# A change to a kernel

A Trainium2 kernel in Tile. Each change is traced through the code before it is run; then its result is given, and at the end why.

## The inputs

From the reference program:

~~~python
kernel_name = 'mk_macaron_d2_jaxref_r8_38b5b1'
~~~

The reference program's inputs, by name, type and shape:

~~~text
L0_attn_x: float32 [8, 256, 128]
L0_attn_w_q: float32 [128, 128]
L0_attn_w_k: float32 [128, 128]
L0_attn_w_v: float32 [128, 128]
L0_attn_w_o: float32 [128, 128]
L0_ffn_W_in: float32 [128, 128]
L0_ffn_in_norm_w: float32 [128]
L0_ffn_Wr: float32 [8, 128]
L0_ffn_expert_bias: float32 [8]
L0_ffn_Wg: float32 [8, 512, 128]
L0_ffn_Wu: float32 [8, 512, 128]
L0_ffn_Wd: float32 [8, 128, 512]
L0_ffn_enorm_w: float32 [8, 128]
L0_ffn_out_norm_w: float32 [128]
L0_ffn_W_out: float32 [128, 128]
L1_attn_W_uv: float32 [128, 256]
L1_attn_W_o: float32 [128, 128]
L1_attn_rpe_in_w: float32 [1, 32]
L1_attn_rpe_hid_w: float32 [3, 32, 32]
L1_attn_rpe_ln_g: float32 [3, 32]
L1_attn_rpe_ln_b: float32 [3, 32]
L1_attn_rpe_out_w: float32 [32, 128]
L1_attn_decay_gamma: float32 [128]
L1_ffn_W_r: float32 [128, 128]
L1_ffn_W_k: float32 [128, 128]
L1_ffn_W_v: float32 [128, 128]
L1_ffn_mu_r: float32 [128]
L1_ffn_mu_k: float32 [128]
~~~

## The kernel

This version passes the check below. Parts that the changes do not touch are left out, as marked.

~~~python
from contextlib import ExitStack
from functools import partial
import concourse.bass as bass
import concourse.tile as tile
from concourse import mybir
from concourse.bass import ts
from concourse.masks import make_identity
from concourse._compat import with_exitstack
F32 = mybir.dt.float32
AF = mybir.ActivationFunctionType
ALU = mybir.AluOpType
AX = mybir.AxisListType
PSUM = bass.MemoryType.PSUM
P = 128
B, S, D = 8, 256, 128
NCH = 4
TPC = 4
CT = TPC * P
H, HD = 16, 8
E, DFF = 8, 512
NFC = DFF // P
FEAT, LAYERS = 32, 3
RMS_EPS = 1.1920928955078125e-07
LN_EPS = 1e-05
GAMMA_LOW = 0.99
BIG = 1e30
I32 = mybir.dt.int32
NTOK = B * S
ROW = D + 1
TT = 256
# ... lines 31 to 34 left out
EARLY = (0, 2), (2, 2), (4, 4), (8, 4), (12, 4)
LATE = (0, 4), (4, 4), (8, 4), (12, 2), (14, 2)
WALL = 3 * DFF + D
@with_exitstack
def macaron_kernel(ctx: ExitStack, tc: tile.TileContext, a: dict, out: bass.AP):
    nc = tc.nc
    const = ctx.enter_context(tc.tile_pool(name="const", bufs=1))
    resid = ctx.enter_context(tc.tile_pool(name="resid", bufs=1))
    norm = ctx.enter_context(tc.tile_pool(name="norm", bufs=2))
    small = ctx.enter_context(tc.tile_pool(name="small", bufs=4))
    xntp = ctx.enter_context(tc.tile_pool(name="xntp", bufs=4))
    banks = ctx.enter_context(ExitStack())
    psum = banks.enter_context(tc.tile_pool(name="psum", bufs=1, space=PSUM))
    turn = {"bank": 0, "pair": 0, "side": ("sa",)}
    def bank(name, tag=None):
        if tag is None or tag == "side":
            tags = ("sa", "sb", "px", "py", "pz") if tag is None else turn["side"]
            tag = tags[turn["bank"] % len(tags)]
            turn["bank"] += 1
        if tag[0] == "p":
            return bank_pair(name, tag)[:, 0, :]
        return psum.tile([P, 512], F32, tag=tag, name=name)
# ... lines 57 to 60 left out
        return psum.tile([P, 2, 512], F32, tag=tag, name=name)
    ident = const.tile([P, P], F32, tag="ident", name="ident")
# ... lines 63 to 65 left out
    mhalf = const.tile([P, 1], F32, tag="mhalf", name="mhalf")
# ... lines 67 to 71 left out
    xs = [resid.tile([P, TPC, D], F32, tag=f"x{c}", name=f"x{c}") for c in range(NCH)]
    def load_x(c):
        nc.sync.dma_start(xs[c], x_src[:, ts(c, TPC), :])
    def pack(name, widths, rows=P):
        t = const.tile([rows, sum(widths)], F32, tag=name, name=name)
        nc.sync.dma_start(t, a[name])
        cuts, o = [], 0
        for w in widths:
            cuts.append(t[:, o : o + w])
            o += w
        return cuts
    load_x(0)
    win, wr_t, inw, eb, tri, slot, base, order, tokid = pack(
        "pack1", [D, E, 1, E, P, 2, E, E, NCH * TPC * 2]
    )
    tokid = tokid.rearrange("p (t k) -> p t k", k=2).bitcast(I32)
    for c in range(1, NCH):
        load_x(c)
    ones = const.tile([P, P], F32, tag="ones", name="ones")
    nc.vector.memset(ones, 1.0)
    zero = const.tile([P, 2 * ROW], F32, tag="zero", name="zero")
    nc.vector.memset(zero, 0.0)
    warm = const.tile([P, 1], F32, tag="warm", name="warm")
# ... lines 95 to 102 stand in the diff
    rpe_hid, rpe_out = pack("pack4", [LAYERS * FEAT, D], rows=FEAT)
    rpe_hid = rpe_hid.rearrange("p (l f) -> p l f", l=LAYERS)
    wq_t, wk_t, wv_t, wo_t, decay, dft, idft, rw_r, rw_k, rw_v, mu_r, mu_k, w_uv, w_go = pack(
        "pack5", [D, D, D, D, D, 2 * 512, 4 * S, D, D, D, 1, 1, 2 * D, D]
    )
    dft = dft.rearrange("p (i f) -> p i f", i=2)
# ... lines 109 to 111 left out
    def fold_mu():
        for dst, src in ((om_r, mu_r), (om_k, mu_k)):
            nc.vector.tensor_scalar(dst, src, -1.0, 1.0, ALU.mult, ALU.add)
    def power_of(out, base, exponent):
        tc.keep_in_program_order(nc.gpsimd.tensor_tensor(out, base, exponent, ALU.pow))
    def bc_last(ap, n):
        return ap.unsqueeze(len(ap.shape)).to_broadcast([*ap.shape, n])
    def inv_rms(src, dst, name, eps=rms_eps):
        n = src.shape[1]
        sq = norm.tile([P, n, D], F32, tag="sq", name=f"sq_{name}")
        nc.scalar.activation(sq, src, AF.Square)
# ... lines 123 to 128 stand in the diff
    def filter_pieces():
        st = {}
        def first():
            st["h"] = rpe.tile([P, 2, FEAT], F32, tag="h", name="rpe_h0")
            for i in range(2):
                nc.scalar.activation(st["h"][:, i, :], rpe_in, AF.Silu, scale=idx_col[:, i : i + 1])
        def normed(l):
            h = st["h"]
            bs = rpe.tile([P, 2, 6], F32, tag="st", name=f"rpe_st{l}")
            mv = rpe.tile([P, 2, 2], F32, tag="mv", name=f"rpe_mv{l}")
            for i in range(2):
                nc.vector.bn_stats(bs[:, i, :], h[:, i, :])
            for i in range(2):
                nc.vector.bn_aggr(mv[:, i, :], bs[:, i, :])
            rs = rpe.tile([P, 2], F32, tag="rs", name=f"rpe_rs{l}")
            nc.vector.tensor_scalar(rs, mv[:, :, 1], LN_EPS, None, ALU.add)
            power_of(rs, rs, mhalf.to_broadcast([P, 2]))
            st["mv"], st["rs"] = mv, rs
        def scaled(l):
            h, mv, rs = st["h"], st["mv"], st["rs"]
            hn = rpe.tile([P, 2, FEAT], F32, tag="hn", name=f"rpe_hn{l}")
            for i in range(2):
                nc.vector.tensor_scalar(
                    hn[:, i, :], h[:, i, :], mv[:, i, 0:1], rs[:, i : i + 1], ALU.subtract, ALU.mult
                )
            row = [P, 2, FEAT]
            nc.vector.tensor_mul(hn, hn, rpe_g[:, l : l + 1, :].to_broadcast(row))
            nc.vector.tensor_add(hn, hn, rpe_b[:, l : l + 1, :].to_broadcast(row))
            st["hn"] = hn
        def turned(name):
            src = st["hn"]
            pt = bank(f"prpe_{name}", "sa")[0:FEAT, 0:S]
# ... lines 161 to 171 left out
        def last():
            pp = bank("prt", "sa")[:, 0 : 2 * D].rearrange("p (i d) -> p i d", i=2)
# ... lines 174 to 176 left out
        pieces = [first]
# ... lines 178 to 185 left out
    def decay_pieces():
        st = {}
        def base_():
            st["lg"] = rpe.tile([P, D], F32, tag="lg", name="lg")
            nc.scalar.activation(st["lg"], decay, AF.Tanh, scale=0.5)
            half = 0.5 * (1.0 - GAMMA_LOW)
            nc.vector.tensor_scalar(st["lg"], st["lg"], half, GAMMA_LOW + half, ALU.mult, ALU.add)
# ... lines 193 to 218 left out
    wout_o = const.tile([P, D], F32, tag="wout_o", name="wout_o")
# ... lines 220 to 231 left out
    def dispatch(f, i, parts, mp):
        t0, nt = parts[i]
        n = f"f{f}_{i}"
        st = {}
        x = xs[t0 // TPC][:, t0 % TPC : t0 % TPC + nt, :]
        hrow = hrows[t0 // TPC][:, t0 % TPC : t0 % TPC + nt]
        slots = slice(t0, t0 + nt)
        def turned():
            pt = bank(f"pxt_{n}", "sa")
            for t in range(nt):
                nc.tensor.transpose(pt[:, ts(t, P)], x[:, t, :], ident)
            st["xt"] = xntp.tile([P, CT], F32, tag="xnt", name=f"xnt_{n}")
            nc.scalar.copy(st["xt"][:, 0 : nt * P], pt[:, 0 : nt * P])
            st["u"] = mp.tile([P, TPC, D + E], F32, tag="u", name=f"u_{n}")[:, 0:nt]
            st["ss"] = small.tile([P, nt], F32, tag="ss", name=f"ss_{n}")
        def measured():
            bs = small.tile([P, nt, 6], F32, tag="ast", name=f"ast_{n}")
            mv = small.tile([P, nt, 2], F32, tag="amv", name=f"amv_{n}")
# ... lines 250 to 255 left out
        def product(i):
            if 2 * i >= nt:
                return
            pp = bank(f"pin_{n}_{i}", "sa" if f else None)[:, 0 : 2 * (D + E)]
            pp = pp.rearrange("p (j d) -> p j d", j=2)
            for j in range(2):
                nc.tensor.matmul(
                    pp[:, j, :], st["xt"][:, ts(2 * i + j, P)], win_r, start=True, stop=True
                )
            u = st["u"][:, 2 * i : 2 * i + 2]
            nc.scalar.copy(u, pp)
            sq = norm.tile([P, 2, D], F32, tag="sq", name=f"sqin_{n}_{i}")
            for j in range(2):
                t = 2 * i + j
                nc.scalar.activation(
                    sq[:, j], u[:, j, 0:D], AF.Square, accum_out=st["ss"][:, t : t + 1]
                )
        def normed():
            ri = small.tile([P, nt], F32, tag="ri", name=f"ri_{n}")
            nc.vector.scalar_tensor_tensor(ri, st["ss"], 1.0 / D, st["z"], ALU.mult, ALU.add)
            if f == 0:
                nc.scalar.activation(ri, ri, AF.Sqrt)
                nc.vector.reciprocal(ri, ri)
# ... lines 279 to 289 stand in the diff
                st["lb"] = small.tile(sh, F32, tag="lb", name=f"lb_{n}")
                nc.vector.tensor_add(st["lb"], st["lg"], eb.unsqueeze(1).to_broadcast(sh))
                st["one"] = small.tile([P, nt, 2, E], F32, tag="one", name=f"one_{n}")
            lb, one = st["lb"], st["one"]
            mx = small.tile([P, nt], F32, tag=f"mx{k}", name=f"mx{k}_{n}")
            nc.vector.tensor_reduce(mx, lb, AX.X, ALU.max)
            eq = small.tile(sh, F32, tag=f"eq{k}", name=f"eq{k}_{n}")
            nc.vector.tensor_tensor(eq, lb, bc_last(mx, E), ALU.is_equal)
            nc.vector.tensor_mul(eq, eq, order.unsqueeze(1).to_broadcast(sh))
            nc.vector.tensor_reduce(mx, eq, AX.X, ALU.max)
            nc.vector.tensor_tensor(one[:, :, k, :], eq, bc_last(mx, E), ALU.is_equal)
            if k == 0:
                nc.vector.scalar_tensor_tensor(lb, one[:, :, 0, :], -BIG, lb, ALU.mult, ALU.add)
            else:
                st["mask"] = small.tile(sh, F32, tag="mask", name=f"mask_{n}")
                nc.vector.tensor_add(st["mask"], one[:, :, 0, :], one[:, :, 1, :])
        def places():
            sh, sh2 = [P, nt, E], [P, nt, 2, E]
            one, mask = st["one"], st["mask"]
            pr = bank(f"prank_{n}", "sa" if f else "sb")[:, 0 : nt * E].rearrange("p (t e) -> p t e", t=nt)
# ... lines 310 to 324 left out
            both = small.tile(sh2, F32, tag="both", name=f"both_{n}")
            nc.vector.tensor_mul(both, st["lg"].unsqueeze(2).to_broadcast(sh2), one)
            nc.vector.tensor_reduce(lsel[:, slots, :], both, AX.X, ALU.add)
            at = small.tile(sh, F32, tag="at_row", name=f"at_row_{n}")
            nc.vector.tensor_add(at, pr, base.unsqueeze(1).to_broadcast(sh))
            nc.vector.tensor_mul(both, at.unsqueeze(2).to_broadcast(sh2), one)
            pos = small.tile([P, nt, 2], F32, tag="pos", name=f"pos_{n}")
            nc.vector.tensor_reduce(pos, both, AX.X, ALU.add)
            st["posi"] = small.tile([P, nt, 2], I32, tag="posi", name=f"posi_{n}")
            nc.vector.tensor_copy(st["posi"], pos)
        def rows(ts_=range(nt)):
            for t in ts_:
                for k in range(2):
                    ins = nc.gpsimd.indirect_dma_start(
                        out=hs,
                        out_offset=bass.IndirectOffsetOnAxis(ap=st["posi"][:, t, k : k + 1], axis=0),
                        in_=hrow[:, t, k, :],
                        in_offset=None,
                    )
                    tc.declare_no_dep(ins.ins, group=f"hs{f}", reason="rows of their own")
# ... lines 345 to 351 stand in the diff
        pc = bank(f"pcnt_{f}", "sb")[:, 0:E]
        nc.tensor.matmul(pc, ones, macc[:, len(parts), :], start=True, stop=True)
        cnt = t_([P, E], "cnt")
        nc.vector.tensor_copy(cnt, pc)
        first = t_([P, E], "first", I32)
        nc.vector.tensor_tensor(first, pc, base, ALU.add)
        zeros(f, first)
        over = t_([P, E, E], "over")
        nc.vector.tensor_tensor(over, bc_last(cnt, E), thr, ALU.is_gt)
        nt = t_([P, E], "nt")
        nc.vector.tensor_reduce(nt, over, AX.X, ALU.add)
        nc.vector.tensor_mul(over, nt.unsqueeze(1).to_broadcast([P, E, E]), upto)
        cum = t_([P, E], "cum")
        nc.vector.tensor_reduce(cum, over, AX.X, ALU.add)
        sh = [P, NT, E]
        le = t_(sh, "le")
        nc.vector.tensor_tensor(le, cum.unsqueeze(1).to_broadcast(sh), tof, ALU.is_le)
        et = t_([P, NT], "et")
        nc.vector.tensor_reduce(et, le, AX.X, ALU.add)
        nc.vector.tensor_mul(le, le, nt.unsqueeze(1).to_broadcast(sh))
# ... lines 372 to 407 left out
        g = mp.tile([P, NCH * TPC, 2], F32, tag="gates", name=f"gates_{f}", bufs=1)
# ... lines 409 to 416 left out
    def experts(f, tab, far, y2, mp, pieces):
# ... lines 418 to 429 left out
        def turn_rows(t):
            n = f"f{f}_{t}"
            pt = bank(f"pht_{n}", "sa")[:, 0:TT]
            for s in range(2):
                nc.tensor.transpose(pt[:, ts(s, P)], hst[t][:, s, 0:D], ident)
            ht[t] = mp.tile([P, TT], F32, tag="ht", name=f"ht_{n}", bufs=2)
            nc.vector.tensor_scalar(ht[t], pt, inw, None, ALU.mult)
# ... lines 437 to 453 left out
        def down(t):
# ... lines 455 to 466 left out
            sq = mp.tile([P, 2, D], F32, tag="ysq", name=f"ysq_{n}", bufs=2)
# ... lines 468 to 475 left out
            for s in range(2):
                ins = nc.gpsimd.indirect_dma_start(
# ... lines 478 to 481 left out
                    bounds_check=2 * NTOK - 1,
                    oob_is_err=False,
                )
                tc.declare_no_dep(ins.ins, group=f"y2{f}", reason="rows of their own")
                tc.add_to_no_dep_group(f"y2{f}", ins.ins)
# ... lines 487 to 489 left out
        turn_rows(0)
        for t in range(NT):
            sg = gate(t)
            if t + 1 < NT:
                turn_rows(t + 1)
            up(t, sg)
            if t < len(pieces):
                pieces[t]()
            if t > 0:
                down(t - 1)
            if t + 3 < NT:
# ... lines 501 to 561 stand in the diff
        n = len(chunks[0])
        for s in range(lag * (len(chunks) - 1) + n):
            for c, stages in enumerate(chunks):
                if 0 <= s - lag * c < n:
                    stages[s - lag * c]()
    def run_experts(f, parts, y2, gp, pieces):
        with tc.tile_pool(name=f"moe{f}", bufs=2, reuse_waits="tile") as mp:
            tab, far = table(f, parts, gp)
            gates = weigh_up(f, gp) if f else None
            experts(f, tab, far, y2, mp, pieces)
        return gates or weigh_up(f, gp)
    def heads(hp):
        qks = [hp.tile([P, 2, 4, CT], F32, tag=f"qk{i}", name=f"qk{i}") for i in range(2)]
        qs, ks = [t[:, 0] for t in qks], [t[:, 1] for t in qks]
        vs = [hp.tile([P, TPC, H, 32], F32, tag=f"v{i}", name=f"v{i}") for i in range(2)]
        ms = [hp.tile([P, 2, H, 32], F32, tag=f"m{i}", name=f"m{i}") for i in range(2)]
        def constant_pieces():
            def lanes(t):
                tc.keep_in_program_order(nc.gpsimd.memset(t, 0.0))
                for gp in range(2):
                    col = (HD + 1) * gp + HD
                    ones_col = t[:, :, ts(gp, H // 2), col : col + 1]
# ... lines 584 to 586 left out
            def ones_row(t):
                row = onehot.unsqueeze(2).to_broadcast([P, 4, CT])
                tc.keep_in_program_order(nc.gpsimd.tensor_copy(t, row))
            return (
                [partial(lanes, t) for t in vs]
                + [partial(clear, t) for t in (*ms, *qs)]
                + [partial(ones_row, t) for t in ks]
            )
# ... lines 595 to 648 stand in the diff
                        for g2 in range(2):
                            nc.tensor.transpose(pt[:, ts(2 * i + g2, P)], osbs[b][:, g2, ts(i, P)], ident)
                    pt = pt.rearrange("p (n e) -> p n e", e=32)
                    pt = pt[:, :, 0 : 2 * (HD + 1)].rearrange("p n (k d) -> p n k d", k=2)
                    ccs[b] = a2.tile([P, H, 2, HD], F32, tag="cc", name=f"cc_{b}")
                    rc = small.tile([P, H, 2], F32, tag="rc", name=f"rc_{b}")
                    nc.vector.reciprocal(rc, pt[:, :, :, HD])
                    nc.vector.tensor_mul(ccs[b], pt[:, :, :, 0:HD], bc_last(rc, HD))
                def turn_heads(b):
                    pc = bank(f"pcc_{b}", "sa")[:, 0:S]
                    for i in range(2):
                        rows = ccs[b][:, ts(i, H // 2)].rearrange("p n k d -> p (n k d)")
                        nc.tensor.transpose(pc[:, ts(i, P)], rows, ident)
                    cts[b] = a2.tile([P, S], F32, tag="ct", name=f"ct_{b}")
                    nc.scalar.copy(cts[b], pc)
                def out_heads(b):
                    pp = bank(f"pwo_{b}", "sa")[:, 0:S].rearrange("p (i d) -> p i d", i=2)
                    for i in range(2):
                        nc.tensor.matmul(pp[:, i, :], cts[b][:, ts(i, P)], wo_t, start=True, stop=True)
                    x = xs[b // 2][:, (b % 2) * 2 : (b % 2) * 2 + 2, :]
                    nc.vector.tensor_add(x, pp, x)
# ... lines 670 to 674 left out
                def scores(s, jp):
                    b, g, c, col = place(s)
# ... lines 677 to 687 left out
                def weights(s, jp):
                    b, g, c, col = place(s)
# ... lines 690 to 705 left out
                def top(s, jp, sc):
                    b, g, _, _ = place(s)
# ... lines 708 to 710 left out
                def turn_top(s):
                    b, g, c, col = place(s)
                    pt = bank_pair(f"pmt_{s}", "py")[:, 0, 0:S]
# ... lines 714 to 721 left out
                    tops[s] = qa
                def power(s, jp, sc):
                    es = a2.tile([P, 2, 2, S], F32, tag="es", name=f"es_{s}_{jp}", bufs=4)
                    nc.scalar.activation(es, sc, AF.Exp, scale=scale)
                    ess[s, jp] = es
                def average(s):
                    b, g, c, _ = place(s)
                    if g == 0:
                        average.po = bank(f"po_{b}", "sb").rearrange("p (g s) -> p g s", g=2)
                    po = average.po[:, g // 2, :]
                    for i in range(2):
                        for j in range(4):
                            nc.tensor.matmul(
                                po[32 * j : 32 * j + 32, :],
                                vs[c][:, (b % 2) * 2 + i, (g % 2) * (H // 2) + (g // 2) * 4 + j, :],
                                ess[s, j // 2][:, j % 2, i, :],
                                start=(g % 2 == 0 and i == 0),
                                stop=(g % 2 == 1 and i == 1),
                            )
                    if g == 3:
                        osbs[b] = a2.tile([P, 2, S], F32, tag="osb", name=f"osb_{b}")
# ... lines 743 to 749 stand in the diff
                    o = 8 * c
# ... lines 751 to 803 stand in the diff
                    step()
# ... lines 805 to 810 stand in the diff
                    new, old, older = s < last, 1 <= s <= last, 2 <= s <= last + 1
                    two = []
                    if older:
                        two.append(weights(s - 2, 1))
                    if new:
                        two.append(scores(s, 0))
                    side_by_side(*two)
                    if older:
                        power(s - 2, 1, two[0][0])
                    if old:
                        turn_top(s - 1)
                    for step in first[s]:
                        step()
                    if new:
                        top(s, 0, two[-1][0])
                    two = []
                    if old:
                        two.append(weights(s - 1, 0))
                    if new:
                        two.append(scores(s, 1))
                    side_by_side(*two)
# ... lines 832 to 840 left out
    def tail(gates, y2):
        with (
            tc.tile_pool(name="work", bufs=1, reuse_waits="tile") as wp,
            tc.tile_pool(name="banks", bufs=1, space=PSUM, reuse_waits="tile") as bp,
        ):
            def work(c, tag, name, shape=(P, TPC, D)):
                return wp.tile(list(shape), F32, tag=f"{tag}{c}", name=f"{name}_{c}")
            def half(c, tag, name):
# ... lines 849 to 851 left out
            def normed(c, n):
                st = {}
                def sums():
                    x = xs[c]
                    bs = small.tile([P, TPC, 6], F32, tag="ast", name=f"bs_{n}_{c}")
                    mv = small.tile([P, TPC, 2], F32, tag="amv", name=f"mv_{n}_{c}")
# ... lines 858 to 861 left out
                    rs = small.tile([P, TPC], F32, tag="ars", name=f"rs_{n}_{c}")
# ... lines 863 to 865 left out
                def rows():
                    off = small.tile([P, TPC], F32, tag="off", name=f"off_{n}_{c}")
# ... lines 868 to 871 left out
                    for t in range(TPC):
                        nc.scalar.activation(
# ... lines 874 to 876 left out
                            bias=off[:, t : t + 1],
                            scale=st["rs"][:, t : t + 1],
                        )
                def turned():
                    st["pt"] = half(c, "a", f"pt_{n}")
                    for t in range(TPC):
                        nc.tensor.transpose(st["pt"][:, ts(t, P)], st["xn"][:, t, :], ident)
# ... lines 884 to 887 left out
            def channel_mix(c, n):
                st, steps = normed(c, n)
                def mixed():
                    pt = st["pt"].rearrange("p (b s) -> p b s", b=2)
# ... lines 892 to 912 left out
                def values():
                    st["pv"] = tokens(half(c, "b", f"pkv_{n}"))
                    project(st["pv"], st["ka"], rw_v)
                def update():
                    th, x = st["th"], xs[c]
                    nc.vector.scalar_tensor_tensor(th, th, 1.0, st["pv"], ALU.add, ALU.mult)
                    nc.vector.scalar_tensor_tensor(x, th, 0.25, x, ALU.mult, ALU.add)
                return [*steps, mixed, keys, receptance, values, update]
            def gated_conv(c):
# ... lines 922 to 926 left out
                def values():
                    pv = tokens(half(c, "b", "pgv"))
                    project(pv, st["xt"], w_uv[:, D : 2 * D])
                    st["v"] = work(c, "D", "gv", seqs)
                    nc.scalar.activation(
                        st["v"].rearrange("p i b d -> p b i d"),
                        pv.rearrange("p (b i) d -> p b i d", b=2),
                        AF.Silu,
                    )
                def gates():
                    pu = half(c, "a", "pgu")
                    nc.tensor.matmul(pu, w_uv[:, 0:D], st["xt"], start=True, stop=True)
# ... lines 939 to 963 left out
                def back():
# ... lines 965 to 978 left out
                def update():
# ... lines 980 to 982 left out
                return [
# ... lines 984 to 992 left out
                    back,
                    gated,
                    update,
                ]
            def store(c):
                nc.sync.dma_start(out_dst[:, ts(c, TPC), :], xs[c])
            rest = [combine(1, c, gates, y2, wp, partial(work, c), partial(half, c)) for c in range(NCH)]
            for c in range(NCH):
                rest[c][0]()
            stagger(
                [
                    [
                        *rest[c][1:],
                        *channel_mix(c, "m0"),
                        *gated_conv(c),
                        *channel_mix(c, "m1"),
                        partial(store, c),
                    ]
                    for c in range(NCH)
# ... lines 1012 to 1028 stand in the diff
        with tc.tile_pool(name="rows0", bufs=2) as gp:
            stagger([dispatch(0, i, EARLY, gp) for i in range(len(EARLY))], 4)
            decays = decay_pieces()
            decays[0]()
            early = filter_pieces()
            with tc.tile_pool(name="heads", bufs=1, reuse_waits="tile") as hp:
                constant_pieces, attention = heads(hp)
                idle = [fold_out, fold_mu, *constant_pieces()]
                idle += [lambda: None] * (len(early) - len(idle))
                gates = run_experts(0, EARLY, y2s[0], gp, [both(*two) for two in zip(early, idle)])
                mixed = combined(0, gates, y2s[0], gp)
                attention(mixed, [dispatch(1, i, LATE, gp) for i in range(len(LATE))], decays[1:])
            gates = run_experts(1, LATE, y2s[1], gp, [])
            banks.close()
            tail(gates, y2s[1])
def _constants():
    import numpy as np
    t = np.arange(S)[:, None]
    angle = np.pi * ((2 * np.arange(S)[None, :] + 1) * t % 1024) / 512.0
# ... lines 1048 to 1062 left out
    onehot = np.zeros((P, 1))
    onehot[HD::32] = 1.0
    return {
        "tri": p < p.T,
        "slot": np.concatenate([p, p + P], axis=1),
        "base": np.tile(REGION * e + 1, (P, 1)),
        "order": np.tile(E - e, (P, 1)),
        "tokid": tokid.view(np.float32),
        "tabc": np.tile(table, (P, 1)),
        "dft": dft.reshape(2, P, 512).transpose(1, 0, 2).reshape(P, -1),
# ... lines 1073 to 1078 stand in the diff
    import concourse.bacc as bacc
    from concourse.bass_utils import run_bass_kernel_spmd
    i = {k: np.asarray(v) for k, v in inputs.items()}
    wd = i["L0_ffn_Wd"].reshape(E, D, NFC, P)
    c = _constants()
    def heads(w):
        return w.reshape(4, 4, HD, D).transpose(3, 1, 0, 2).reshape(D, D)
    def rows(v):
# ... lines 1087 to 1089 left out
    def col(v):
        return v.reshape(P, 1)
    laid = {
        "x": i["L0_attn_x"],
        "pack1": side_by_side(
            i["L0_ffn_W_in"],
            i["L0_ffn_Wr"].T,
            col(i["L0_ffn_in_norm_w"]),
            rows(i["L0_ffn_expert_bias"]),
            c["tri"],
            c["slot"],
            c["base"],
            c["order"],
            c["tokid"],
        ),
        "pack2": c["tabc"].astype(np.float32),
# ... lines 1106 to 1111 stand in the diff
            col(i["L0_ffn_out_norm_w"]),
            i["L0_ffn_W_out"].T,
        ),
        "pack4": side_by_side(
            i["L1_attn_rpe_hid_w"].transpose(1, 0, 2).reshape(FEAT, -1), i["L1_attn_rpe_out_w"]
        ),
        "pack5": side_by_side(
            heads(i["L0_attn_w_q"]),
            heads(i["L0_attn_w_k"]),
            i["L0_attn_w_v"].reshape(2, 2, 4, HD, D).transpose(4, 1, 0, 2, 3).reshape(D, D),
            i["L0_attn_w_o"].reshape(D, 2, 2, 4, HD).transpose(1, 3, 2, 4, 0).reshape(D, D),
            rows(i["L1_attn_decay_gamma"]),
# ... lines 1124 to 1128 left out
            col(i["L1_ffn_mu_r"]),
            col(i["L1_ffn_mu_k"]),
# ... lines 1131 to 1155 left out
~~~

## The check

Each version is built for the chip and then run in the instruction-level simulator with its race detector on. The run must end, and the outputs must be finite and agree with the reference within bounds. A version can fail by a data race, a semaphore race, a deadlock, NaN or inf, wrong values, a read of memory that it has not written, or a refusal by the build. The simulator fills memory that was never written with NaN and refuses most reads of bytes that still belong to an earlier tile. Tile gives a tile its slot at its first write; tiles of one tag take their slots in the order in which the code first writes them, while other ready work may be reordered; a deadlock over slots is found when the kernel is built.

## Change 1, to the kernel above

~~~diff
--- before.py
+++ after.py
@@ -95,8 +95,8 @@
     nc.scalar.activation(warm, rms_eps, AF.Sqrt)
     hs = tc.dram_tile([HS_ROWS, ROW], F32, name="hs")
     (tabc,) = pack("pack2", [2 * E * E + 2 * NT * E + NT])
-    idx_col, onehot, rpe_in, rpe_g, rpe_b, onw, wout_t = pack(
-        "pack3", [2, 1, FEAT, LAYERS * FEAT, LAYERS * FEAT, 1, D]
+    idx_col, onehot, lanes8, rpe_in, rpe_g, rpe_b, onw, wout_t = pack(
+        "pack3", [2, 1, 1, FEAT, LAYERS * FEAT, LAYERS * FEAT, 1, D]
     )
     rpe_g = rpe_g.rearrange("p (l f) -> p l f", l=LAYERS)
     rpe_b = rpe_b.rearrange("p (l f) -> p l f", l=LAYERS)
@@ -123,6 +123,11 @@
         nc.vector.tensor_reduce(dst, sq, AX.X, ALU.add)
         nc.scalar.activation(dst, dst, AF.Sqrt, bias=eps, scale=1.0 / D)
         nc.vector.reciprocal(dst, dst)
+    def both(*pieces):
+        def run():
+            for piece in pieces:
+                piece()
+        return run
     tf = const.tile([P, 4, D], F32, tag="tf", name="tf")
     filt = const.tile([P, 2, D], F32, tag="filt", name="filt")
     rpe = ctx.enter_context(tc.tile_pool(name="rpe", bufs=2))
@@ -279,11 +284,14 @@
                 nc.vector.tensor_copy(hrow[:, :, :, D].bitcast(I32), tokid[:, slots])
             else:
                 power_of(ri, ri, mhalf.to_broadcast([P, nt]))
+            st["ri"] = ri
+        def logits():
             st["lg"] = small.tile([P, nt, E], F32, tag="lg", name=f"lg_{n}")
-            nc.vector.tensor_mul(st["lg"], st["u"][:, :, D : D + E], bc_last(ri, E))
-            for t in range(nt):
+            nc.vector.tensor_mul(st["lg"], st["u"][:, :, D : D + E], bc_last(st["ri"], E))
+        def scaled(ts_=range(nt)):
+            for t in ts_:
                 u = st["u"][:, t, 0:D].unsqueeze(1).to_broadcast([P, 2, D])
-                nc.scalar.activation(hrow[:, t, :, 0:D], u, AF.Copy, scale=ri[:, t : t + 1])
+                nc.scalar.activation(hrow[:, t, :, 0:D], u, AF.Copy, scale=st["ri"][:, t : t + 1])
         def choice(k):
             sh = [P, nt, E]
             if k == 0:
@@ -345,7 +353,9 @@
                     tc.add_to_no_dep_group(f"hs{f}", ins.ins)
                     tc.keep_in_program_order(ins)
         halves, choices = ([partial(p, i) for i in range(2)] for p in (product, choice))
-        return turned, *halves, measured, normed, *choices, places, rows
+        if f == 0:
+            return turned, *halves, measured, both(normed, logits, scaled), *choices, places, rows
+        return turned, *halves, measured, normed, logits, scaled, *choices, places, rows
     def table(f, parts, mp):
         def t_(shape, name, dt=F32):
             return mp.tile(shape, dt, tag=f"tab_{name}", name=f"tab_{name}_{f}", bufs=1)
@@ -501,61 +511,65 @@
                 fetch_rows(t + 3)
                 fetch_weights(t + 3)
         down(NT - 1)
-    def combine(f, c, gates, y2, mp, work=None, half=None):
-        n = f"f{f}_{c}"
-        st = {}
-        work = work or (lambda tag, name: norm.tile([P, TPC, D], F32, tag={"A": "acc", "B": "at", "C": "sq"}[tag], name=f"{name}_{n}"))
+    def combine(f, c, gates, y2, mp, work=None, half=None, tiles=(0, TPC), st=None):
+        t0, nt = tiles
+        n = f"f{f}_{c}_{t0}"
+        here, own = slice(t0, t0 + nt), range(nt)
+        st = {} if st is None else st
+        def work_(tag, name):
+            tag = {"A": "acc", "B": "at", "C": "sq"}[tag]
+            return norm.tile([P, TPC, D], F32, tag=tag, name=f"{name}_{n}")
+        work = work or work_
         half = half or (lambda tag, name: bank(f"{name}_{n}", "side"))
+        my = {}
         def fetch():
-            st["y"] = mp.tile([P, 2, TPC, ROW], F32, tag="y", name=f"y_{n}", bufs=4 if f else 2)
+            if "y" not in st:
+                st["y"] = mp.tile([P, 2, TPC, ROW], F32, tag="y", name=f"y_{n}", bufs=4 if f else 2)
             for k in range(2):
-                r = k * NTOK + c * CT
-                nc.sync.dma_start(st["y"][:, k], y2[r : r + CT, :].rearrange("(t p) c -> p t c", p=P))
+                r = k * NTOK + c * CT + t0 * P
+                src = y2[r : r + nt * P, :].rearrange("(t p) c -> p t c", p=P)
+                nc.sync.dma_start(st["y"][:, k, here], src)
         def sums():
-            y = st["y"]
-            st["cf"] = small.tile([P, 2, TPC], F32, tag="cf", name=f"cf_{n}")
-            nc.vector.tensor_scalar(st["cf"], y[:, :, :, D], 1.0 / D, RMS_EPS, ALU.mult, ALU.add)
-            half = mhalf.unsqueeze(2).to_broadcast([P, 2, TPC])
-            power_of(st["cf"], st["cf"], half)
+            my["cf"] = small.tile([P, 2, nt], F32, tag="cf", name=f"cf_{n}")
+            y = st["y"][:, :, here, D]
+            nc.vector.tensor_scalar(my["cf"], y, 1.0 / D, RMS_EPS, ALU.mult, ALU.add)
+            power_of(my["cf"], my["cf"], mhalf.unsqueeze(2).to_broadcast([P, 2, nt]))
         def added():
-            y, cf = st["y"], st["cf"]
-            nc.vector.tensor_mul(cf, cf, gates[:, ts(c, TPC), :].rearrange("p t k -> p k t"))
+            y, cf = st["y"][:, :, here], my["cf"]
+            at = slice(c * TPC + t0, c * TPC + t0 + nt)
+            nc.vector.tensor_mul(cf, cf, gates[:, at, :].rearrange("p t k -> p k t"))
             acc = work("A", "acc")
-            for t in range(TPC):
-                scale = cf[:, 0, t : t + 1]
-                if f:
-                    nc.scalar.activation(acc[:, t], y[:, 0, t, 0:D], AF.Copy, scale=scale)
-                else:
-                    nc.vector.tensor_scalar(acc[:, t], y[:, 0, t, 0:D], scale, None, ALU.mult)
-            for t in range(TPC):
+            for t in own:
+                nc.scalar.activation(acc[:, t], y[:, 0, t, 0:D], AF.Copy, scale=cf[:, 0, t : t + 1])
+            for t in own:
                 nc.vector.scalar_tensor_tensor(
                     acc[:, t], y[:, 1, t, 0:D], cf[:, 1, t : t + 1], acc[:, t], ALU.mult, ALU.add
                 )
-            st["acc"] = acc
+            my["acc"] = acc
         def turned():
-            acc = st["acc"]
+            acc = my["acc"]
             pt = half("a", "pan")
-            for t in range(TPC):
+            for t in own:
                 nc.tensor.transpose(pt[:, ts(t, P)], acc[:, t, :], ident)
-            st["at"] = work("B", "at").rearrange("p t d -> p (t d)")
-            nc.scalar.copy(st["at"], pt)
-            st["ss"] = small.tile([P, TPC], F32, tag="ss", name=f"oss_{n}")
+            my["at"] = work("B", "at").rearrange("p t d -> p (t d)")
+            nc.scalar.copy(my["at"][:, 0 : nt * P], pt[:, 0 : nt * P])
+            my["ss"] = small.tile([P, nt], F32, tag="ss", name=f"oss_{n}")
             sq = work("C", "osq")
-            for t in range(TPC):
-                nc.scalar.activation(sq[:, t], acc[:, t], AF.Square, accum_out=st["ss"][:, t : t + 1])
+            for t in own:
+                nc.scalar.activation(sq[:, t], acc[:, t], AF.Square, accum_out=my["ss"][:, t : t + 1])
         def produced():
-            ri = small.tile([P, TPC], F32, tag="ri", name=f"ori_{n}")
-            nc.vector.tensor_scalar(ri, st["ss"], 1.0 / D, RMS_EPS, ALU.mult, ALU.add)
-            power_of(ri, ri, mhalf.to_broadcast([P, TPC]))
+            ri = small.tile([P, nt], F32, tag="ri", name=f"ori_{n}")
+            nc.vector.tensor_scalar(ri, my["ss"], 1.0 / D, RMS_EPS, ALU.mult, ALU.add)
+            power_of(ri, ri, mhalf.to_broadcast([P, nt]))
             pp = half("b", "pout").rearrange("p (t d) -> p t d", t=TPC)
-            for t in range(TPC):
-                nc.tensor.matmul(pp[:, t, :], st["at"][:, ts(t, P)], wout_o, start=True, stop=True)
-            st["ri"], st["pp"] = ri, pp
+            for t in own:
+                nc.tensor.matmul(pp[:, t, :], my["at"][:, ts(t, P)], wout_o, start=True, stop=True)
+            my["ri"], my["pp"] = ri, pp
         def update():
-            x = xs[c]
-            for t in range(TPC):
+            x = xs[c][:, here]
+            for t in own:
                 nc.vector.scalar_tensor_tensor(
-                    x[:, t], st["pp"][:, t], st["ri"][:, t : t + 1], x[:, t], ALU.mult, ALU.add
+                    x[:, t], my["pp"][:, t], my["ri"][:, t : t + 1], x[:, t], ALU.mult, ALU.add
                 )
         return fetch, sums, added, turned, produced, update
     def stagger(chunks, lag):
@@ -595,54 +609,83 @@
         def attention(mixing, leaving, filter_ends):
             scale = HD**-0.5
             with tc.tile_pool(name="at2", bufs=2, reuse_waits="tile") as a2:
-                lns, normed, flat, qkc, osbs, ccs, cts, ess, tops = ({} for _ in range(9))
-                def norm_sums(c):
-                    x = xs[c]
-                    st = small.tile([P, TPC, 6], F32, tag="ast", name=f"ast_{c}")
-                    mv = small.tile([P, TPC, 2], F32, tag="amv", name=f"amv_{c}")
-                    for t in range(TPC):
-                        nc.vector.bn_stats(st[:, t, :], x[:, t, :])
-                    for t in range(TPC):
+                lns, normed, flat, osbs, ccs, cts, ess, tops = ({} for _ in range(8))
+                def norm_sums(c, tiles=(0, TPC)):
+                    t0, nt = tiles
+                    st = small.tile([P, nt, 6], F32, tag="ast", name=f"ast_{c}_{t0}")
+                    mv = small.tile([P, nt, 2], F32, tag="amv", name=f"amv_{c}_{t0}")
+                    for t in range(nt):
+                        nc.vector.bn_stats(st[:, t, :], xs[c][:, t0 + t, :])
+                    for t in range(nt):
                         nc.vector.bn_aggr(mv[:, t, :], st[:, t, :])
-                    rs = small.tile([P, TPC], F32, tag="ars", name=f"ars_{c}")
+                    rs = small.tile([P, nt], F32, tag="ars", name=f"ars_{c}_{t0}")
                     nc.vector.tensor_scalar(rs, mv[:, :, 1], LN_EPS, None, ALU.add)
-                    power_of(rs, rs, mhalf.to_broadcast([P, TPC]))
-                    lns[c] = mv, rs
-                def norm_rows(c):
-                    mv, rs = lns[c]
-                    xn = norm.tile([P, TPC, D], F32, tag="xn", name=f"xn_a_{c}")
-                    for t in range(TPC):
-                        nc.vector.tensor_scalar(
-                            xn[:, t, :], xs[c][:, t, :], mv[:, t, 0:1], rs[:, t : t + 1], ALU.subtract, ALU.mult
+                    power_of(rs, rs, mhalf.to_broadcast([P, nt]))
+                    lns[c, t0] = mv, rs
+                def norm_rows(c, tiles=(0, TPC)):
+                    t0, nt = tiles
+                    mv, rs = lns[c, t0]
+                    off = small.tile([P, nt], F32, tag="off", name=f"off_{c}_{t0}")
+                    nc.vector.scalar_tensor_tensor(off, mv[:, :, 0], -1.0, rs, ALU.mult, ALU.mult)
+                    xn = norm.tile([P, TPC, D], F32, tag="xn", name=f"xn_a_{c}_{t0}")
+                    for t in range(nt):
+                        nc.scalar.activation(
+                            xn[:, t, :],
+                            xs[c][:, t0 + t, :],
+                            AF.Identity,
+                            bias=off[:, t : t + 1],
+                            scale=rs[:, t : t + 1],
                         )
-                    normed[c] = xn
-                def turn_rows(c):
-                    pt = bank(f"pxn_a_{c}", "side")
-                    for t in range(TPC):
-                        nc.tensor.transpose(pt[:, ts(t, P)], normed[c][:, t, :], ident)
-                    xt = xntp.tile([P, CT], F32, tag="xnt", name=f"xnt_a_{c}")
-                    nc.scalar.copy(xt, pt)
-                    flat[c] = xt
-                def to_heads(c, i):
-                    pp = bank(f"pqk_{c}_{i}", "side")
-                    nc.tensor.matmul(pp, (wq_t, wk_t)[i], flat[c], start=True, stop=True)
-                    if i == 0:
-                        qkc[c] = a2.tile([P, 2, CT], F32, tag="qkc", name=f"qkc_{c}")
-                    nc.scalar.copy(qkc[c][:, i], pp)
-                    if i == 1:
-                        there = tc.dram_tile([P, 2, CT], F32, name=f"heads{c}")
-                        nc.sync.dma_start(there, qkc[c])
-                        back = there.rearrange("(j g d) i s -> j d i g s", j=4, g=4)
-                        for j in range(4):
-                            nc.sync.dma_start(qks[c % 2][32 * j : 32 * j + HD], back[j])
-                def values(c):
-                    pv = bank(f"pv_{c}", "side").rearrange("p (t d) -> p t d", t=TPC)
-                    for t in range(TPC):
-                        nc.tensor.matmul(pv[:, t, :], flat[c][:, ts(t, P)], wv_t, start=True, stop=True)
+                    normed[c, t0] = xn
+                def turn_rows(c, tiles=(0, TPC)):
+                    t0, nt = tiles
+                    pt = bank(f"pxn_a_{c}_{t0}", "side")
+                    for t in range(nt):
+                        nc.tensor.transpose(pt[:, ts(t, P)], normed[c, t0][:, t, :], ident)
+                    xt = xntp.tile([P, CT], F32, tag="xnt", name=f"xnt_a_{c}_{t0}")
+                    nc.scalar.copy(xt[:, 0 : nt * P], pt[:, 0 : nt * P])
+                    flat[c, t0] = xt
+                def to_heads(c, tiles=(0, TPC)):
+                    t0, nt = tiles
+                    m = nt * P
+                    both = a2.tile([P, 2, CT], F32, tag="qkc", name=f"qkc_{c}_{t0}")[:, :, 0:m]
+                    if 2 * m <= 512:
+                        pp = bank(f"pqk_{c}_{t0}", "side").rearrange("p (i s) -> p i s", i=2)
+                    for i in range(2):
+                        if 2 * m > 512:
+                            pp = bank(f"pqk_{c}_{t0}_{i}", "side").unsqueeze(1)
+                        out = pp[:, i % pp.shape[1], :]
+                        nc.tensor.matmul(out, (wq_t, wk_t)[i], flat[c, t0][:, 0:m], start=True, stop=True)
+                        if 2 * m > 512:
+                            nc.scalar.copy(both[:, i], out)
+                    if 2 * m <= 512:
+                        nc.scalar.copy(both, pp)
+                    there = tc.dram_tile([P, 2, m], F32, name=f"heads{c}_{t0}")
+                    nc.sync.dma_start(there, both)
+                    back = there.rearrange("(j g d) i s -> j d i g s", j=4, g=4)
+                    for j in range(4):
+                        nc.sync.dma_start(
+                            qks[c % 2][32 * j : 32 * j + HD, :, :, t0 * P : t0 * P + m], back[j]
+                        )
+                def heads_of_first(g):
+                    m = P - HD * g
+                    pp = bank(f"pqk1_{g}", "side").rearrange("p (i s) -> p i s", i=2)
+                    for i in range(2):
+                        w = (wq_t, wk_t)[i][:, HD * g : P]
+                        nc.tensor.matmul(pp[0:m, i, :], w, flat[0, 0][:, 0:S], start=True, stop=True)
+                    nc.vector.tensor_scalar(
+                        ks[0][0:m, g, 0:S], pp[0:m, 1, :], lanes8[0:m], onehot[0:m], ALU.mult, ALU.add
+                    )
+                    nc.scalar.activation(qs[0][0:m, g, 0:S], pp[0:m, 0, :], AF.Copy, scale=lanes8[0:m])
+                def values(c, tiles=(0, TPC)):
+                    t0, nt = tiles
+                    pv = bank(f"pv_{c}_{t0}", "side").rearrange("p (t d) -> p t d", t=TPC)[:, 0:nt]
+                    for t in range(nt):
+                        nc.tensor.matmul(pv[:, t, :], flat[c, t0][:, ts(t, P)], wv_t, start=True, stop=True)
                     pv = pv.rearrange("p t (h d) -> p t h d", h=H)
                     for gp in range(2):
                         col, h = (HD + 1) * gp, ts(gp, H // 2)
-                        nc.scalar.copy(vs[c % 2][:, :, h, col : col + HD], pv[:, :, h, :])
+                        nc.scalar.copy(vs[c % 2][:, t0 : t0 + nt, h, col : col + HD], pv[:, :, h, :])
                 def turn_back(b):
                     pt = bank(f"pot_{b}", "sa")
                     for i in range(2):
@@ -743,7 +786,7 @@
                         nc.scalar.copy(osbs[b], average.po)
                 last = 4 * B
                 first, second = ({s: [] for s in range(last + 8)} for _ in range(2))
-                def at(s, one, two, *more):
+                def at(s, one, two=None, *more):
                     first[s] += [one] if one else []
                     second[s] += [p for p in (two, *more) if p]
                 for c in range(NCH):
@@ -751,53 +794,76 @@
                     b = 2 * c
                     at(o + 6, partial(turn_back, b), partial(turn_heads, b))
                     at(o + 7, partial(out_heads, b), None)
-                    at(o + 10, partial(turn_back, b + 1), partial(turn_heads, b + 1))
-                    at(o + 11, partial(out_heads, b + 1), None)
-                    turned, half0, half1, measured, normed_, choice0, choice1, places, rows = leaving[c]
+                    if c < NCH - 1:
+                        at(o + 10, None, partial(turn_back, b + 1), partial(turn_heads, b + 1))
+                        at(o + 11, partial(out_heads, b + 1), None)
+                    turned, half0, half1, measured, normed_, logits, scaled, *choices, places, rows = leaving[c]
                     if c < NCH - 2:
+                        n = c + 1
                         at(o + 12, None, turned)
-                        at(o + 13, None, half0, measured)
-                        at(o + 15, None, half1)
-                        at(o + 16, None, None, normed_)
-                        at(o + 18, None, choice0)
-                        at(o + 19, None, choice1)
-                        at(o + 20, None, None, places)
+                        at(o + 13, None, half0)
+                        at(o + 14, half1, measured)
+                        at(o + 15, None, normed_)
+                        at(o + 16, None, logits)
+                        at(o + 17, None, choices[0], partial(scaled, [0, 1]))
+                        at(o + 19, None, partial(scaled, [2, 3]))
+                        at(o + (20 if n < NCH - 2 else 18), None, choices[1])
+                        at(o + (21 if n < NCH - 2 else 19), None, places)
                         for i in range(TPC):
-                            at(o + 21 + i, None, partial(rows, [i]))
+                            at(o + (21 if n < NCH - 2 else 20) + i, None, partial(rows, [i]))
                     elif c == NCH - 2:
-                        at(o + 12, turned, half0, measured)
-                        at(o + 13, half1, None, normed_)
-                        at(o + 14, None, choice0)
-                        at(o + 15, None, choice1, places, rows)
+                        at(o + 12, None, turned)
+                        at(o + 13, half0, half1, measured)
+                        at(o + 14, normed_)
+                        at(o + 15, logits, choices[0])
+                        at(o + 16, choices[1], scaled)
+                        at(o + 17, places, rows)
                     else:
-                        at(o + 8, turned, half0, half1, measured)
-                        at(o + 9, normed_, choice0)
-                        at(o + 10, None, choice1, places, rows)
-                        turned, half0, half1, measured, normed_, choice0, choice1, places, rows = leaving[NCH]
-                        at(o + 12, turned, half0, half1, measured)
-                        at(o + 13, normed_, choice0, choice1, places, rows)
-                    if 1 <= c < NCH - 1:
+                        at(o + 8, turned, half0, half1, measured, normed_)
+                        at(o + 9, logits, scaled, choices[0])
+                        t2, h20, h21, measured2, normed2, logits2, scaled2, *choices2, places2, rows2 = leaving[NCH]
+                        at(
+                            o + 10,
+                            partial(turn_back, b + 1),
+                            choices[1],
+                            partial(turn_heads, b + 1),
+                            partial(out_heads, b + 1),
+                            t2,
+                            measured2,
+                            places,
+                            h20,
+                            rows,
+                            h21,
+                            normed2,
+                            logits2,
+                            scaled2,
+                            *choices2,
+                            places2,
+                            rows2,
+                        )
+                    if c < NCH - 1:
                         n = c + 1
-                        sums, added, turned, produced, update = mixing[n]
-                        at(o - 2, None, None, sums)
-                        at(o - 1, None, None, added)
-                        at(o, turned, produced)
-                        at(o + 1, update, partial(norm_sums, n))
-                        at(o + 2, None, partial(norm_rows, n))
-                        at(o + 3, None, partial(turn_rows, n))
-                        at(o + 4, partial(to_heads, n, 0), partial(to_heads, n, 1))
-                        at(o + 5, partial(values, n), None)
+                        sums, added, turned, produced, update = mixing[n + 1]
+                        at(o - 1 if c else 0, sums if not c else None, sums if c else None)
+                        at(o, None, added)
+                        at(o + 1, turned, produced)
+                        at(o + 2, update)
+                        at(o + 3, None, partial(norm_sums, n))
+                        at(o + 4, None, partial(norm_rows, n))
+                        at(o + 5, partial(turn_rows, n), partial(to_heads, n))
+                        at(o + 6, None, partial(values, n))
                 turn["side"] = ("sa", "px", "py", "pz")
                 for step in filter_ends:
                     step()
+                seqs = (0, 2), (2, 2)
                 ahead = [
                     [
-                        *mixing[c],
-                        *(partial(step, c) for step in (norm_sums, norm_rows, turn_rows)),
-                        *(partial(to_heads, c, i) for i in range(2)),
-                        partial(values, c),
+                        *mixing[i],
+                        *(partial(step, 0, seqs[i]) for step in (norm_sums, norm_rows, turn_rows)),
+                        partial(heads_of_first, 0) if i == 0 else partial(to_heads, 0, seqs[i]),
+                        partial(values, 0, seqs[i]),
                     ]
-                    for c in range(2)
+                    for i in range(2)
                 ]
                 lag = 2
                 for i, step in enumerate(ahead[0]):
@@ -805,6 +871,8 @@
                     if i >= lag:
                         ahead[1][i - lag]()
                 turn["side"] = ("sa",)
+                for g in range(1, 4):
+                    at(g - 1, partial(heads_of_first, g), None)
                 for i, step in enumerate(ahead[1][-lag:]):
                     at(i, step, None)
                 for s in range(last + 8):
@@ -1012,17 +1080,16 @@
                 ],
                 3,
             )
-    def both(*pieces):
-        def run():
-            for piece in pieces:
-                piece()
-        return run
     def combined(f, gates, y2, gp):
-        chunks = [combine(f, c, gates, y2, gp) for c in range(NCH)]
-        for chunk in chunks[:2]:
-            chunk[0]()
-        ahead = [chunk[0] for chunk in chunks[2:]] + [lambda: None] * 2
-        return [(sums, both(rest[0], fetch), *rest[1:]) for fetch, (_, sums, *rest) in zip(ahead, chunks)]
+        shared = {}
+        units = [combine(f, 0, gates, y2, gp, tiles=(t, 2), st=shared) for t in (0, 2)]
+        units += [combine(f, c, gates, y2, gp) for c in range(1, NCH)]
+        for fetch, *_ in units[:3]:
+            fetch()
+        lists = [list(rest) for _, *rest in units]
+        for after, ahead in ((1, 3), (2, 4)):
+            lists[after][1] = both(lists[after][1], units[ahead][0])
+        return lists
     EN = mybir.EngineType
     y2s = [tc.dram_tile([2 * NTOK, ROW], F32, name=f"y2{f}") for f in range(2)]
     with tc.manual_schedule(engines={EN.PE, EN.DVE, EN.Activation, EN.SP}):
@@ -1073,6 +1140,7 @@
         "idft": (dft.T / S).reshape(4, P, S).transpose(1, 0, 2).reshape(P, -1),
         "idx_col": np.concatenate([p, p + P], axis=1),
         "onehot": onehot,
+        "lanes8": p % 32 < HD,
     }
 def kernel(**inputs):
     import numpy as np
@@ -1106,6 +1174,7 @@
         "pack3": side_by_side(
             c["idx_col"],
             c["onehot"],
+            c["lanes8"],
             rows(i["L1_attn_rpe_in_w"]),
             rows(i["L1_attn_rpe_ln_g"]),
             rows(i["L1_attn_rpe_ln_b"]),
~~~

### Trace

1. The hunks, in order.
- pack3 gains `lanes8`, width 1, as third column group; the host adds it to `_constants` and to the pack3 list.
- `both` moves ahead of `dispatch`.
- `normed` is split into `normed`, `logits`, `scaled(ts_)`; `st["ri"]` (small tag "ri", 4 slots) and `u` (rows0 tag "u", 2 slots) live longer.
- `dispatch` returns 9 stages for f=0 and 11 for f=1.
- `combine` takes `tiles` and a shared `st`; chunk 0 becomes two units with one `y` tile; the first product moves to ScalarE.
- Attention: `norm_sums`, `norm_rows`, `turn_rows`, `to_heads`, `values` take `tiles`; new "off" tile; `heads_of_first` writes `qs[0]`, `ks[0]` from PSUM.
- The `at` timetable is rewritten; `combined` builds five units.

2. Pack3. Widths `[2, 1, 1, FEAT, ...]` match the host order idx_col, onehot, lanes8, rpe_in. `p` is [P,1], since `np.concatenate([p, p + P], axis=1)` feeds a width-2 field, so `p % 32 < HD` is [P,1]. It is boolean, as `tri` already is inside pack1, and concatenation beside float columns gives 0.0 and 1.0. The tile grows by 4 bytes per partition.

3. Names. `both` in `places` and in `to_heads` is local to those functions; `dispatch` itself does not assign it, so `both(normed, logits, scaled)` finds the outer one. `leaving` is LATE (f=1), and the 11 stages unpack with `*choices` taking two. For f=0 the stagger still sees nine stages, with `ri` set before `logits`.

4. Head layout in `heads_of_first`. The DRAM path sends row 32j+8g+d to partition 32j+d of group g. The new path takes weight columns 8g..127, so output partition p is row 8g+p; at p=32j+d that is 32j+8g+d, the same. For g=3, m=104 and the last needed partition is 96+7=103, inside m. For g=1, m=120.
Other partitions: `ks` gets pp*lanes8+onehot, so 1 at 8, 40, 72 and 0 at 9..31. Is partition 104 lost at g=3? It is not written, and `ones_row` already put 1 there. At g=0..2 it is written as 0+1. `qs` gets 0 outside the eight lanes, what the clear left there.

5. Operands. The matmul has K=128, M=m, N=256; two outputs fill one 512-column bank. Both have `start=True`; the second clears the first's written bits but not its data, as the Trainium skill's PSUM page says, and nothing accumulates on either half. Evacuation reads fp32 PSUM and writes SBUF with [m,1] scalars, all at partition 0. VectorE and ScalarE both read this bank; they belong to one PSUM tile, whose same-bank accesses by two engines are serialized.

6. When are groups written? g=0 is in `ahead[0]`. g=1,2,3 go to first[0], first[1], first[2]. `scores(s,0)` is issued at the start of loop s, so s=1 follows first[0], s=2 follows first[1], s=3 follows first[2]. Columns 256..511 come from `to_heads(0,(2,2))`. Each `ahead` list has 5+3+1+1=10 steps; with lag 2 eight of unit 1 run, and to_heads lands in first[0], values in first[1]. Batch 1 starts at s=4. `flat[0,0]` stays alive until first[2]; xnt has 4 slots, and the next new one after `flat[0,2]` is `turn_rows(1)` at first[5]. Closed.

7. `to_heads`. For nt=2, m=256: one bank viewed [P,2,256], two matmuls, one copy. For nt=4, m=512: `unsqueeze(1)` gives shape[1]=1, index 0, and each bank is copied before the next is taken. Destination `[8,2,4,m]` matches `back[j]` in shape; its i and g steps merge (4*CT and CT). n=2 writes `qks[0]` at second[13], after weights(7,1) at loop 9.

8. Shared `y`, 2 slots. Unit 0 creates it, unit 1 reuses `st["y"]` and fetches tiles 2..3, unit 2 takes slot two. The chunk 2 fetch follows unit 1's `added`, which follows unit 0's `added` by the lag; chunk 3 follows `added` of unit 2 in second[0]. Index 1 of each list is `added`, because `fetch` was dropped. Chunk 1 is mixing[2]: c=0 uses `mixing[n + 1]` with n=1. Last trip c=2 uses mixing[4], which exists. No fetch waits on a reader emitted later. Rows `c*CT + t0*P` give 0..255 and 256..511.

9. The single-slot "sa" bank: `produced` leaves `pp` held until `update`. Can another "sa" user fall between? c=0: produced second[1], update first[2], appended before `heads_of_first(3)`. In first[1], `turned`, `heads_of_first(2)` and `values` all precede it. c=1: produced second[9], update first[10]; `turn_back(1)` moved to second[10], after it. c=2: second[17] holds choices[0] and scaled before produced, update first[18], and turn_back(3) is at second[18]. Other side steps copy out within their own step; `turn_top` uses "py", average "sb". No cycle.

10. Leaving order. c=0: normed 15, logits 16, choice0 and scaled[0,1] 17, scaled[2,3] 19, choice1 20, places and rows 21..24. c=1 (n=2): choice1 26, places 27, scaled[2,3] 27, rows 28..31. c=2: logits first[31], choice0 second[31], choice1 first[32], scaled second[32], places first[33], rows second[33]. c=3: out_heads(6) first[31], turned first[32], logits first[33], then places and rows in 34. The fifth follows out_heads(7); h21 returns since 2>=2. Slot "u": c=2's is last read by scaled in second[32]; c=3 writes the other slot, whose reader ended at 27; the fifth writes in 34. `places` stay ascending, so prefix counts keep their order. The inner lines of `places` are left out, but the diff does not touch them.

11. Values and normalization. off=-mean*rs as bias with scale rs equals the former subtract and multiply. `off` is written before the ScalarE reads. `values(2)` at second[14] overwrites `vs[0]`. The average call lines are left out; osb for batch 1 is read at second[10], so its average (s=7) must precede that, and step 14 is later. `values(1)` at second[6] precedes s=8. Slots osb, cc, ct have two each; batch b+1 is read before b+3 is written.

12. `combine` partial tiles: `at` is written and read only in 0:nt*P, `pt` likewise, `acc` over `own`. Tail calls default to tiles (0,4) with fresh `st`, so indices are the old ones. The "ri" tag: between 15 and 19 the only other allocation is `ori` at 17; four slots suffice.

13. Weighing: no fault was found. The riskiest new access is the direct write of `qs[0]`/`ks[0]` just before each group's scores; `at(g - 1, partial(heads_of_first, g), None)` with m = P - HD*g closes it. Next is the "sa" hold of `pp`, closed by `at(o + 2, update)` with turn_back moved to the second half. The forecast is a pass, with residual risk in the left-out loop lines.

Verdict before the run: it passes the check (chance of passing: 85 in 100).

### Result

The version passed the check. It also gave the right result on a Trainium2 chip.

## Why change 1 passed

A near version deadlocked:

~~~text
DeadlockException: Deadlock detected!
Tile pqk1_3_2646 (needed by I-2647, InstMatmult from kernel.py::675) is waiting for a slot of tag 'sa' of pool 'psum' (bufs=1); all of that tag's slots are held by pout_f0_1_0_2624.
If the tiles on a line above must be live at the same time, raise bufs= for their tag or give some of them another tag.
  line 1221, in kernel: with tile.TileContext(nc) as tc:
~~~

From that version to this one:

~~~diff
--- before.py
+++ after.py
@@ -796,5 +796,5 @@
                     at(o + 7, partial(out_heads, b), None)
                     if c < NCH - 1:
-                        at(o + 10, partial(turn_back, b + 1), partial(turn_heads, b + 1))
+                        at(o + 10, None, partial(turn_back, b + 1), partial(turn_heads, b + 1))
                         at(o + 11, partial(out_heads, b + 1), None)
                     turned, half0, half1, measured, normed_, logits, scaled, *choices, places, rows = leaving[c]
@@ -848,5 +848,5 @@
                         at(o, None, added)
                         at(o + 1, turned, produced)
-                        at(o + 2, None, update)
+                        at(o + 2, update)
                         at(o + 3, None, partial(norm_sums, n))
                         at(o + 4, None, partial(norm_rows, n))
~~~

The place most likely to break is the single slot of tag "sa" in pool "psum". `produced` takes it for `pout` and stores it in `my["pp"]`; only `update` reads it last. With `turn["side"] = ("sa",)` every side step inside the loop uses that slot. For c=0, `at(o + 1, turned, produced)` puts `produced` in second[1] and `at(o + 2, update)` puts `update` in first[2]. `at(g - 1, partial(heads_of_first, g), None)` for g=3 also goes to first[2], but it is appended after the `for c in range(NCH)` loop, so `update` runs first.

The near version had `at(o + 2, None, update)`, which placed `update` in second[2], behind `heads_of_first(3)`. Its message names that pair: `pqk1_3_2646` waits for 'sa', held by `pout_f0_1_0_2624`.

The other differing line guards c=1. `turn_back(1)` in first[10] would be appended one pass of c before `update`, and so would come while `pout` is held from second[9]; it now stands in second[10] (that deadlock: not run). The deciding rule comes from the stated slot rule and the message: tiles of one tag take slots in code order, and where the tag has one slot and `manual_schedule` fixes the engines' order, the last reader of the held tile must come before the next tile's first write if it would otherwise stand, as `update` did in the near version, on its engine behind work that waits for that write.

The trace in hindsight. Step 9 decided it: it asked whether another "sa" user falls between `produced` and `update`, and placed c=0, c=1 and c=2 correctly, including the append order in first[2] and the moved `turn_back`. Step 13 ranked the direct `qs[0]`/`ks[0]` write above this hold, while the near run broke on the hold. Step 4's zeros in `qs` rest on the left-out body of `clear`; steps 10 and 11 lean on the left-out lines of `places` and the left-out `average` call, as they say. The simulator pass settles those doubts for the simulator, and the correct chip run for that run.

To carry over. When a timetable change adds users of a one-slot PSUM tag, list each step in append order between the step that fills a tile and the later step that reads it last, including steps appended by later loops.
